# A change to a kernel

A Trainium2 kernel in raw Bass. Each change is traced through the code before it is run; then its result is given, and at the end why.

## The inputs

From the reference program:

~~~python
kernel_name = 'mk_seq_preln_d2_jaxref_r8_21b268'
~~~

The reference program's inputs, by name, type and shape:

~~~text
L0_attn_token_embeddings: float32 [8, 512, 128]
L0_attn_splat_positions: float32 [64, 128]
L0_attn_splat_log_scales: float32 [64]
L0_attn_splat_amplitudes: float32 [64]
L0_attn_Wv: float32 [128, 128]
L0_attn_Wo: float32 [128, 128]
L0_ffn_weight: float32 [128, 128]
L0_ffn_ln_gamma: float32 [128]
L0_ffn_ln_beta: float32 [128]
L1_attn_Wqa: float32 [128, 64]
L1_attn_Wqb: float32 [64, 128]
L1_attn_Wkva: float32 [128, 32]
L1_attn_Wkvb: float32 [32, 64]
L1_attn_Wout: float32 [128, 128]
L1_attn_bout: float32 [128]
L1_ffn_w_router: float32 [16, 128]
L1_ffn_gate_up_proj: float32 [16, 128, 512]
L1_ffn_down_proj: float32 [16, 256, 128]
L1_ffn_w_gate: float32 [256, 128]
L1_ffn_w_up: float32 [256, 128]
L1_ffn_w_down: float32 [128, 256]
~~~

## The kernel

This version passes the check below. Parts that the changes do not touch are left out, as marked.

~~~python
from contextlib import ExitStack
import numpy as np
import concourse.bass as bass
from concourse import mybir
F32, BF16 = mybir.dt.float32, mybir.dt.bfloat16
I32, U32 = mybir.dt.int32, mybir.dt.uint32
ALU = mybir.AluOpType
ACT = mybir.ActivationFunctionType
AX = mybir.AxisListType.X
REDUCE_ADD, REDUCE_MAX = bass.bass_isa.ReduceOp.add, bass.bass_isa.ReduceOp.max
P = 128
B, T = 8, 512
TILES = T // P
NSPLAT = 64
H, KVH, HD = 16, 4, 8
GRP = H // KVH
QC, KC = H * HD, KVH * HD
RC = QC + KC
NE, FE = 16, 256
# ... lines 20 to 23 left out
ROW = 2 * P + 1
NOBODY = B * T
SLOTS = B * T // P + NE - 1
OUT_R = 8
FULL = (SLOTS - 2) // OUT_R
LANES, AHEAD, BEHIND = 4, 4, 10
MAX_UNITS, SCORE_UNITS = [], []
for pieces in ([(3, 0, 0, 512)], [(3, 1, 0, 512)], [(0, 0, 0, 128), (2, 0, 128, 384)], [(0, 1, 0, 128), (2, 1, 128, 384)],
               [(1, 0, 0, 256), (1, 1, 256, 256)]):
    MAX_UNITS += [(0, pieces), (1, pieces)]
for pieces in ([(0, 0, 0, 512)], [(0, 1, 0, 512)], [(1, 0, 0, 384), (3, 0, 384, 128)], [(1, 1, 0, 384), (3, 1, 384, 128)],
               [(2, 0, 0, 256), (2, 1, 256, 256)]):
    SCORE_UNITS += [(1, pieces), (0, pieces)]
UNITS = len(SCORE_UNITS)
HALF = P // 2
SHIFT_ROW = 48
SPLITS = ((0, 0), (1, 0), (2, 0), (0, 1), (1, 1), (0, 2))
RUNS = ((0, 3), (3, 2), (5, 1))
AV_ORDER = [0, 1, 3, 2]
AV_NEEDS = {0: 4, 1: 8, 3: 8, 2: 10}
MAX_BANKS, SC_BANKS = 3, 2
W_RING = UNITS
PLAN = {(0, 1): [('SPLITA', 1)],
# ... lines 47 to 55 stand in the diff
 (1, 9): [('UP0', -1)],
 (2, 0): [('ROUTER', -1)],
 (2, 1): [('CT', 0)],
 (2, 4): [('GATE1', -1)],
 (2, 5): [('UP1', -1)],
 (2, 6): [('AVT', 0)],
 (2, 7): [('T2', 2)],
 (2, 9): [('QKV0', 2)],
 (3, 0): [('RANK', -1)],
 (3, 3): [('QKV1', 2)],
 (3, 4): [('DOWN', -1), ('CT', 1)]}
DVE_STEPS = {'AVT': [('AVT', 0)],
 'DOWN': [('DOWN', 3)],
 'GATE0': [('GATE0', 0)],
 'GATE1': [('GATE1', 0)],
 'OUTP': [('OUTP', 0), ('STATS3A', 1), ('STATS3B', 2)],
 'QKV0': [('QKV0C', 0), ('QKV0S', 0)],
 'QKV1': [('QKV1C', 0), ('QKV1S', 0)],
 'RANK': [('RANK0', 0), ('RANK1', 1), ('RANK2', 1), ('RANK3', 4)],
 'ROUTER': [('ROUTER0', 1), ('ROUTER1', 1), ('ROUTER2', 3), ('ROUTER3', 4), ('ROUTER4', 6), ('EXPERT_IN', 7)],
 'UP0': [('UP0', 0)],
 'UP1': [('UP1', 0)],
 'Y': [('Y', 0), ('STATS2A', 0), ('STATS2B', 2)]}
ACT_STEPS = {'CT': [('CT', 0)],
 'GATE0': [('GATE0', 0)],
 'GATE1': [('GATE1', 0)],
 'OT': [('OT', 0)],
 'QKV0': [('HIGH', 3), ('MID', 3)],
 'QKV1': [('HIGH', 1), ('MID', 5)],
 'ROUTER': [('ROUTER', 2)],
 'SPLITA': [('SPLITA', 0)],
 'SPLITB': [('SPLITB', 0)],
 'T2': [('T2', 0)],
 'T3': [('T3', 0)]}
POOL_STEPS = {'OUTP': [('NORM3', 8)],
 'QKV0': [('ADD', 1), ('REST', 3), ('LOW', 4)],
 'QKV1': [('ADD', 0), ('REST', 1), ('LOW', 3)],
 'ROUTER': [('EXPERT_IN', 4)],
# ... lines 94 to 100 stand in the diff
    out, n = {}, {"pre": 0, "post": 0}
    for kv in range(KVH):
        for u in range(UNITS):
            for name, off in PLAN.get((kv, u), ()):
                if (off < 0 and not prev) or (off > 0 and not nxt):
                    continue
                bank = "pre" if name in PRE_PIECES else "post"
                out.setdefault((kv, u), []).append((name, off, n[bank]))
                n[bank] += 1
    return out, n
def steps_of(order, steps):
    out = {}
    for (kv, u), pieces in order.items():
        for name, off, n in pieces:
            for step, delay in steps.get(name, ()):
                out.setdefault(divmod(kv * UNITS + u + delay, UNITS), []).append((step, name, off, n))
    return out
PRE_USES, POST_USES = plan(True, True)[1]["pre"], plan(True, True)[1]["post"]
HEAD = [("Y", 0), ("T2", 0), ("QKV0", 0), ("QKV1", 0), ("Y", 1), ("SPLITA", 0), ("SPLITB", 0),
        ("T2", 1), ("QKV0", 1), ("QKV1", 1)]
HEAD_MAX = {("T2", 1): range(0, 4), ("QKV0", 1): range(4, UNITS)}
SELECT_AT = {("SPLITB", 0): 0, ("T2", 1): 1, ("QKV0", 1): 2, ("QKV1", 1): 3}
HEAD_USES = len(HEAD) + 1
# ... lines 124 to 130 stand in the diff
    return b // 2 + b % 2
def rows_copied(item):
    kv, i = divmod(item, 3)
    if kv == 0:
        return (1, None, 2)[i]
    return 4 * kv - 2 + (1, 3, 4)[i]
def pre_use(b, n):
    return HEAD_USES + (n if isinstance(b, int) and b == 0 else FIRST_PRE + PRE_USES * (b - 1) + n)
def post_use(b, n):
    return n if isinstance(b, int) and b == 0 else FIRST_POST + POST_USES * (b - 1) + n
def tail_use(name):
    same = [x for x in TAIL if (x in PRE_PIECES) == (name in PRE_PIECES)]
    first = pre_use(B - 1, plan(True, False)[1]["pre"]) if name in PRE_PIECES else post_use(B, 0) + 1
    return first + same.index(name)
def bank_uses(name, b, kv=None):
    if isinstance(b, int) and (name, b) in HEAD:
        return HEAD.index((name, b)) + 1
    if name == "CT" and kv == 0 and isinstance(b, int) and b == 0:
        return HEAD_USES
    if name in TAIL and isinstance(b, int) and b == B - 1:
        return tail_use(name) + 1
    off = {0: 1, None: None}.get(kv, 0) if name == "CT" else next(o for v in PLAN.values() for p, o in v if p == name)
    body = b - off
    order, _ = plan(not isinstance(body, int) or body > 0, not isinstance(body, int) or body < B - 1)
    n = next(n for (slot, u), v in order.items() for p, o, n in v if p == name and (kv is None or CT_OF[slot] == kv))
    return (pre_use if name in PRE_PIECES else post_use)(body, n) + 1
# ... lines 157 to 184 left out
def build(nc, ins, out):
    ctx = ExitStack()
    with ctx:
# ... lines 188 to 196 left out
        xres = sb("xres", [P, B + 1, TILES, P])
# ... lines 198 to 204 left out
        two = range(2)
# ... lines 206 to 210 left out
        before = sb("before", [P, P], BF16)
# ... lines 212 to 233 left out
        down_t = sb("down_t", [P, 2, P])
# ... lines 235 to 281 left out
        top, pri = sb("top", [P, TILES, NE]), sb("pri", [P, TILES])
        onehot = sb("onehot", [P, TILES + 1, NE], BF16)
        place, place_s = sb("place", [P, TILES, NE]), sb("place_s", [P, TILES])
        place_i = [sb(f"place_i{i}", [P, TILES], U32) for i in two]
        th, sg = sb("th", [P, T]), sb("sg", [P, T])
        hid = sb("hid", [P, 2, T])
        rows = [sb(f"rows{i}", [P, TILES, ROW]) for i in two]
        pad_rows = sb("pad_rows", [P, ROW])
        cnt, cnt_i, ntile_i = sb("cnt", [P, NE]), sb("cnt_i", [P, NE], I32), sb("ntile_i", [P, NE], I32)
        ntile, ends = sb("ntile", [P, NE]), sb("ends", [P, NE])
        slot_no = sb("slot_no", [P, 1])
        ended, s_tmp = sb("ended", [P, NE]), sb("s_tmp", [P, NE])
        s_val = sb("s_val", [P, 6])
        s_tab, s_row = sb("s_tab", [P, 2]), sb("s_row", [2, P], I32)
        base_i = sb("base_i", [1, NE], I32)
        slot = [expert_tile([P, ROW]) for i in range(OUT_R)]
        d_xt = [expert_tile([P, P]) for i in two]
        d_th = [expert_tile([P, FE]) for i in two]
        d_h = [expert_tile([P, FE]) for i in two]
        d_ht = [expert_tile([P, FE]) for i in two]
        d_out = [expert_tile([P, P]) for i in range(OUT_R)]
        last_th, last_sg = w_ring[0:2], w_ring[2:4]
        bank = [ctx.enter_context(nc.psum_tensor(f"bank{i}", [P, T], F32)) for i in range(8)]
        MAXB, SCB, AVB, PREB, POSTB = bank[0:3], bank[3:5], bank[5], bank[6], bank[7]
        SELB = bank[3:6] + bank[7:8]
        XTB, D2B, EGB, OB, ZTB = bank[0:2], bank[2], bank[3], bank[4:6], bank[6:8]
        GT_AT = TILES * NSPLAT
        M_AT = GT_AT + NSPLAT
        names = """w_p w_small w_ffn w_attn w_moe w_rope w_experts
            const_pool const_dve ident_ready s_dve s_act s_pe1 s_copy1 s_pe2 s_copy2 beta_part wq_ready
            x_loaded0 x_loaded1 x_loaded2 x_loaded3
            a_stats a_rstd a_mid a_xn a_xt_ps a_xt a_d2_ps a_d2 a_e_ps a_e a_gt_ps a_gt a_et a_m_ps a_m a_o_ps a_den a_x1
            a_stats2 a_rstd2 a_zn a_zt_ps a_zt a_zmax zlim_part zlim_row zlim_one zlim_all zlim
            pre_full pre_free post_full post_free
            zclip x2 arg2 arg3 a_arg a_arg2 xbias rstd2 centred2 xn2_ready rope_mul v_ready rope_add part_hi rest_lo part_mid part_lo
            sel_zero sel_ready first_ps first_rows first_keys parts_stored0 parts_stored1 parts_loaded0 parts_loaded1
# ... lines 318 to 324 stand in the diff
        block = ctx.enter_context(nc.Block())
        @block.sync
        def _(sp):
            load = lambda dst, src, sm: sp.dma_start(dst, src).then_inc(s[sm], 16)
            for q in lanes:
                load(xres[:, q], x_d[q], f"x_loaded{q}")
            load(w_in["p"][:], ins["p"], "w_p")
            with nc.allow_non_contiguous_dma(reason="columns of one value for each partition"):
                load(logs[:], ins["logs"].rearrange("(p a) -> p a", a=1), "w_small")
                load(amp[:], ins["amp"].rearrange("(p a) -> p a", a=1), "w_small")
                load(gamma_c[:], ins["gamma"].rearrange("(p a) -> p a", a=1), "w_small")
                load(beta_c[:], ins["beta"].rearrange("(p a) -> p a", a=1), "w_small")
            for n in ("wv", "wo"):
                load(w_in[n][:], ins[n], "w_attn")
            load(w_in["wffn"][:], ins["wffn"], "w_ffn")
            for n in ("wqa", "wqb", "wkva", "wkvb"):
                load(w_in[n][:], ins[n], "w_attn")
            load(w_in["bout"][:], ins["bout"].rearrange("(a f) -> a f", a=1), "w_attn")
            load(w_in["router"][:], ins["router"], "w_moe")
            load(w_in["wg"][:], ins["wg"].rearrange("(c p) f -> p c f", p=P), "w_moe")
            load(w_in["wu"][:], ins["wu"].rearrange("(c p) f -> p c f", p=P), "w_moe")
            load(w_in["wd"][:], ins["wd"], "w_moe")
            for q in lanes:
                sp.wait_ge(s[f"x_loaded{q}"], 16)
                load(xres[:, LANES + q], x_d[LANES + q], f"x_loaded{q}")
# ... lines 350 to 357 left out
            sp.wait_ge(s["pad_ready"], 1)
            sp.dma_start(rows_d[NE * CAP:NE * CAP + P, :], pad_rows[:]).then_inc(s["pads_sent"], 16)
            sp.wait_ge(s["const_pool"], 20)
            def parts_to_rows(b, par, past):
                sp.wait_ge(s["pre_free"], bank_uses("SPLITB", b))
# ... lines 363 to 376 left out
            def shift_to_rows(b, par, kv, groups):
                g = kv % 2
                sp.wait_ge(s["pre_free"], bank_uses("CT", b, kv))
# ... lines 380 to 401 left out
            sp.wait_ge(s["table"], 1)
            for e in range(PADS_SP):
                end = sp.value_load(base_i[0:1, e:e + 1], min_val=0, max_val=NE * CAP)
                sp.dma_start(rows_d[bass.ds(end, P), :], pad_rows[:]).then_inc(s["pads_sent"], 16)
            for i in two:
                sp.wait_ge(s[f"rows_sent{i}"], 16 * TILES * B // 2)
            sp.wait_ge(s["pads_sent"], 16 * (NE + 1))
            sp.wait_ge(s["table_ready"], 1)
# ... lines 410 to 424 left out
        def _(pool):
# ... lines 426 to 459 left out
            def centre1(b):
                if b >= 3:
                    pool.wait_ge(s["a_gt_ps"], b - 2)
                g.tensor_tensor(a_xn[b % 3][:], xres[:, b], wide(f_rs[:, b, 2]), ALU.add).then_inc(s["a_mid"], 1)
# ... lines 464 to 478 left out
            def res(b):
                return xres[:, b] if isinstance(b, int) else xres[:, bass.ds(b, 1)].rearrange("p a j f -> p (a j) f")
            def norm2(b):
                pool.wait_ge(s["arg2"], 2 * b + 2)
                root(rs2[:, 1], rs2[:, 0], "rstd2")
                g.tensor_tensor(xn2[:], res(b), wide(rs2[:, 2]), ALU.add).then_inc(s["centred2"], 1)
# ... lines 485 to 487 left out
            def norm3(b):
# ... lines 489 to 492 left out
                g.tensor_tensor(xn3[:], res(b), wide(rs3[:, 2]), ALU.add).then_inc(s["centred3"], 1)
# ... lines 494 to 496 left out
            def expert_in(b, par, past):
# ... lines 498 to 500 left out
                g.tensor_tensor(rows[par][:, :, 0:P], xn3[:], wide(score[:, 1]), ALU.mult).then_inc(s["expert_in"], 1)
            def values(b, par, n):
                pool.wait_ge(s["pre_free"], n)
                if not isinstance(b, int) or b >= 2:
                    pool.wait_ge(s["av_ps"], 4 * KVH * (b - 1))
                for e in two:
                    dst = vv[par][:].rearrange("p j (a e) c -> p (j a) e c", e=2)[:, :, e, 16 * e:16 * e + HD]
                    g.tensor_copy(dst, v_next[:].rearrange("p j (a e d) -> p (j a) e d", e=2, d=HD)[:, :, e]).then_inc(s["v_ready"], 1)
            def xbias(b):
                pool.wait_ge(s["centred2"], b + 1)
                xb = res(b)
                g.tensor_tensor(xb, xb, bout_rows[:].unsqueeze(1).to_broadcast([P, TILES, P]), ALU.add)\
                 .then_inc(s["xbias"], 1)
            def add(b, hf):
                if not isinstance(b, int) or 2 * b + hf:
                    pool.wait_ge(s["rest_lo"], 2 * b + hf)
                pool.wait_ge(s["rope_mul"], 6 * b + 3 * hf + 3)
                g.tensor_tensor(rot[:], rot_c[:], rot_s[:], ALU.add).then_inc(s["rope_add"], 1)
            def part_rest(b, hf):
                if not isinstance(b, int) or 2 * b + hf:
                    pool.wait_ge(s["part_lo"], 2 * b + hf)
                pool.wait_ge(s["part_hi"], 2 * b + hf + 1)
                g.tensor_tensor(rest[:], rot[:], parts[:, 2 * hf:2 * hf + 2, :, 0], ALU.subtract).then_inc(s["rest_lo"], 1)
            def part_low(b, hf):
                pool.wait_ge(s["part_mid"], 2 * b + hf + 1)
# ... lines 526 to 533 stand in the diff
                    g.tensor_tensor(idle_pool[:, 0:1], idle_pool[:, 1:2], idle_pool[:, 1:2], ALU.add)
                g.indirect_dma_start(rows_d, bass.IndirectOffsetOnAxis(place_i[par][:, j:j + 1], 0), rows[par][:, j, :],
                                     None, bounds_check=NE * CAP - 1, oob_is_err=False)\
                 .then_inc(s[f"rows_sent{par}"], 16)
            for b in two:
                norm2(b)
                xbias(b)
                for hf in two:
                    add(b, hf)
                    part_rest(b, hf)
                    part_low(b, hf)
                if b == 0:
                    values(0, 0, HEAD.index(("QKV1", 0)) + 1)
            def body(b, par, past, prev=True, nxt=True):
                steps = steps_of(plan(prev, nxt)[0], POOL_STEPS)
                before_prev = past + par - 1 if not isinstance(past, int) or prev else 0
                for kv in range(KVH):
                    for u in range(UNITS):
                        if (kv, u) in SCATTER_AT and b >= 2:
                            down_scatter(b - 2, par, SCATTER_AT[kv, u])
                        if (kv, u) == VALUES_AT and nxt:
                            values(b + 1, 1 - par, bank_uses("QKV1", b + 1))
                        for step, name, off, _ in steps.get((kv, u), ()):
# ... lines 557 to 564 left out
                            else:
                                {"ADD": add, "REST": part_rest, "LOW": part_low}[step](b + 2, int(name[3]))
# ... lines 567 to 588 left out
        def _(act):
# ... lines 590 to 605 left out
            for dst, src in ((wvt[:], bank[0][:, 0:128]), (splat_t[:], bank[0][:, 128:192]),
                             (wqat[:], bank[0][0:64, 192:320]), (wkvat[:], bank[0][0:32, 320:448]),
                             (router_t[:], bank[0][:, 448:464]), (gate_t[:], bank[1][:, 0:256]),
                             (up_t[:], bank[1][:, 256:512]), (down_t[:], bank[2][:, 0:256].rearrange("p (c f) -> p c f", c=2))):
# ... lines 610 to 633 left out
            def centre_z(b):
# ... lines 635 to 637 left out
                for j in range(TILES):
                    a.activation(a_zn[b % 2][:, j], xres[:, b, j], ACT.Identity, bias=a_rs[:, b, 3, j:j + 1], scale=a_rs[:, b, 1, j:j + 1])\
# ... lines 640 to 647 left out
            def t2(b, n):
                act.wait_ge(s["pre_full"], n + 1)
                a.copy(xt2[:], PREB[:]).then_inc(s["pre_free"], 1)
            def high(b, hf):
                act.wait_ge(s["rope_add"], 2 * b + hf + 1)
                if hf == 0 and (not isinstance(b, int) or b > 0):
                    act.wait_ge(s["pre_full"], bank_uses("SPLITB", b - 1))
# ... lines 655 to 658 left out
            def split_a(b, n, par, past):
# ... lines 660 to 662 left out
                a.copy(qt[:, 0:2], PREB[:].bitcast(BF16).rearrange("p (c t) -> p c t", c=2)).then_inc(s["pre_free"], 1)
            def split_b(b, n):
                act.wait_ge(s["pre_full"], n + 1)
                both = PREB[:].bitcast(BF16)
                a.copy(qt[:, 2], both[:, 0:T])
                a.copy(kt[:], both[0:3 * KC, T:2 * T]).then_inc(s["pre_free"], 1)
            def ct(gb, kv, n, groups):
                act.wait_ge(s["pre_full"], n + 1)
                act.wait_ge(s[f"shift_loaded{kv % 2}"], 32 * groups)
                a.copy(shift_t[kv % 2][:], PREB[:].bitcast(BF16)[0:2 * GRP * TILES, 0:P]).then_inc(s["pre_free"], 1)
            def ot(b, n):
                act.wait_ge(s["post_full"], n + 1)
                a.copy(o_t[:], POSTB[:]).then_inc(s["post_free"], 1)
            def t3(b, n):
                act.wait_ge(s["post_full"], n + 1)
                a.copy(xt3[:], POSTB[:]).then_inc(s["post_free"], 1)
# ... lines 679 to 681 left out
            def gate(b, n, hf):
                act.wait_ge(s["post_full"], n + 1)
                a.activation(th[:], POSTB[:], ACT.Tanh, scale=0.5).then_inc(s["tanh_g"], 1)
            def av_copy(b, pair):
                act.wait_ge(s["av_ps"], 4 * (KVH * b + 2 * pair + 2))
                a.copy(av_sb[pair][:], AVB[:]).then_inc(s["av_copied"], 1)
# ... lines 688 to 720 left out
            def body(b, par, past, prev=True, nxt=True):
                steps = steps_of(plan(prev, nxt)[0], ACT_STEPS)
                for kv in range(KVH):
                    for u in range(UNITS):
# ... lines 725 to 748 left out
                        if u == AV_COPY_AT and kv == 2:
                            av_copy(b, 0)
                        if u == AV_COPY_AT and kv == 0 and prev:
# ... lines 752 to 758 left out
            for name in TAIL:
                n = tail_use(name)
# ... lines 761 to 766 left out
            for hf in two:
                act.wait_ge(s["last_inner"], 2 * hf + 1)
                a.activation(last_th[hf][:], bank[2 * hf][:], ACT.Tanh, scale=0.5).then_inc(s["tanh_g"], 1)
            act.wait_ge(s["table"], 1)
            for e in range(PADS_SP, NE):
                end = act.value_load(base_i[0:1, e:e + 1], min_val=0, max_val=NE * CAP)
                a.dma_start(rows_d[bass.ds(end, P), :], pad_rows[:]).then_inc(s["pads_sent"], 16)
# ... lines 774 to 800 left out
        def _(dve):
# ... lines 802 to 821 left out
            v.tensor_reduce(small_s(3), squares[:], AX, ALU.add).then_inc(s["s_dve"], 1)
# ... lines 823 to 827 left out
            v.tensor_reduce(small[:, 8:9], w_in["wffn"][:], AX, ALU.add, apply_absolute_value=True).then_inc(s["beta_part"], 1)
# ... lines 829 to 834 left out
            def res(b):
                if isinstance(b, int):
                    return lambda j: xres[:, b, j]
                return lambda j: xres[:, bass.ds(b, 1), j].rearrange("p a f -> p (a f)")
            def front(b):
# ... lines 840 to 842 left out
                v.tensor_scalar(f_rs[:, b, 0], f_mv[:, b, :, 1], LN_EPS, None, ALU.add).then_inc(s["a_arg"], 1)
                v.tensor_scalar(f_rs[:, b, 2], f_mv[:, b, :, 0], -1.0, None, ALU.mult).then_inc(s["a_arg"], 1)
            def tables():
                dve.wait_ge(s["s_copy2"], 5)
                v.tensor_scalar(small[:, 10:11], small[:, 9:10], 1.0 / (P * P), EPS_BETA, ALU.mult, ALU.add).then_inc(s["wq_ready"], 1)
# ... lines 848 to 859 left out
                v.memset(xres[:, B], 1.0).then_inc(s["const_dve"], 1)
# ... lines 861 to 866 left out
                v.tensor_copy(pad_rows[:, 2 * P:ROW].bitcast(I32), s_val[:, 1:2].bitcast(I32)).then_inc(s["pad_ready"], 1)
                dve.wait_ge(s["s_dve"], 10)
                v.tensor_copy(e_base[:], e_start[:]).then_inc(s["s_dve"], 1)
            def distance(b):
                dve.wait_ge(s["a_d2_ps"], b + 1)
                v.tensor_scalar(a_et[b % 3], D2B[0:NSPLAT, :], small_s(2), 0.0, ALU.add, ALU.min).then_inc(s["a_d2"], 1)
# ... lines 873 to 877 left out
            def attended(b, h):
# ... lines 879 to 881 left out
                v.tensor_scalar(den[:, 0, 2 * h:2 * h + 2], o[:, :, P], EPS_SPLAT, None, ALU.add).then_inc(s["a_den"], 1)
# ... lines 883 to 885 left out
                for j in two:
                    xb = res(b)(2 * h + j)
                    v.scalar_tensor_tensor(xb, o[:, j, 0:P], den[:, 1, 2 * h + j:2 * h + j + 1], xb, ALU.mult, ALU.add)\
                     .then_inc(s["a_x1"], 1)
            def stats_z(b):
# ... lines 891 to 893 left out
                v.tensor_scalar(a_rs[:, b, 0], a_mv[:, b, :, 1], 1.0 + FFN_LN_EPS, LN_EPS * FFN_LN_EPS, ALU.mult, ALU.add)\
# ... lines 895 to 930 left out
            def y(b, n):
                dve.wait_ge(s["pre_full"], n + 1)
                xb = xres[:, b] if isinstance(b, int) else xres[:, bass.ds(b, 1)].rearrange("p a j f -> p (a j) f")
                v.scalar_tensor_tensor(xb, PREB[:].rearrange("p (j f) -> p j f", j=TILES), small[:, 5:6], xb, ALU.mult, ALU.add)\
                 .then_inc(s["pre_free"], 1)
            def stats2(b, half):
                if half == 0:
                    dve.wait_ge(s["pre_free"], bank_uses("Y", b))
# ... lines 939 to 942 left out
                v.tensor_scalar(rs2[:, 0], mv2[:, :, 1], LN_EPS, None, ALU.add).then_inc(s["arg2"], 1)
                v.tensor_scalar(rs2[:, 2], mv2[:, :, 0], -1.0, None, ALU.mult).then_inc(s["arg2"], 1)
            def qkv(b, n, hf, part):
# ... lines 946 to 948 left out
                o = PREB[:, 0:2 * (RC + KC)].rearrange("p (j f) -> p j f", j=2)
# ... lines 950 to 985 left out
            def avt(b, par, pair, n):
                dve.wait_ge(s["post_full"], n + 1)
                o = POSTB[:].rearrange("p (j h c) -> p j h c", j=TILES, h=2 * GRP)
                v.reciprocal(rden[:], o[:, :, :, HD]).then_inc(s["o_rden"], 1)
                dve.wait_ge(s["o_rden"], 2 * b + pair + 1)
                v.tensor_tensor(o_tok[par][:, :, HALF * pair:HALF * (pair + 1)].rearrange("p j (h d) -> p j h d", h=2 * GRP),
                                o[:, :, :, 0:HD], rden[:].unsqueeze(3).to_broadcast([P, TILES, 2 * GRP, HD]), ALU.mult)\
                 .then_inc(s["post_free"], 1)
            def outp(b, n):
                dve.wait_ge(s["post_full"], n + 1)
                dve.wait_ge(s["xbias"], b + 1)
                xb = xres[:, b] if isinstance(b, int) else xres[:, bass.ds(b, 1)].rearrange("p a j f -> p (a j) f")
                v.tensor_tensor(xb, POSTB[:].rearrange("p (j f) -> p j f", j=TILES), xb, ALU.add).then_inc(s["post_free"], 1)
            def stats3(b, half):
                if half == 0:
                    dve.wait_ge(s["post_free"], bank_uses("OUTP", b))
# ... lines 1002 to 1005 left out
                v.tensor_scalar(rs3[:, 0], mv3[:, :, 1], LN_EPS, None, ALU.add).then_inc(s["arg3"], 1)
                v.tensor_scalar(rs3[:, 2], mv3[:, :, 0], -1.0, None, ALU.mult).then_inc(s["arg3"], 1)
            def router(b, n, part):
                lg = POSTB[:, 0:TILES * NE].rearrange("p (j e) -> p j e", j=TILES)
# ... lines 1010 to 1013 left out
                elif part == 1:
                    dve.wait_ge(s["route"], 5 * b + 1)
                    v.tensor_tensor(top[:], lg, wide(lmax[:]), ALU.is_ge).then_inc(s["post_free"], 1)
                elif part == 2:
                    dve.wait_ge(s["post_free"], n + 1)
# ... lines 1019 to 1026 left out
            def expert_in(b, par, past):
                dve.wait_ge(s["score_tanh"], b + 1)
                v.tensor_scalar(score[:, 1], score[:, 0], 0.5, 0.5, ALU.mult, ALU.add).then_inc(s["route"], 1)
                dve.wait_ge(s[f"rows_sent{par}"], 16 * TILES * past)
                num = token_no[:, b] if isinstance(b, int) else token_no[:, bass.ds(b, 1)].rearrange("p a j -> p (a j)")
                v.tensor_copy(rows[par][:, :, 2 * P].bitcast(I32), num).then_inc(s["numbered"], 1)
            def gate(b, n, hf):
                if hf:
                    dve.wait_ge(s["pre_free"], bank_uses("UP0", b))
                dve.wait_ge(s["tanh_g"], 2 * b + hf + 1)
                v.scalar_tensor_tensor(sg[:], th[:], 1.0, POSTB[:], ALU.add, ALU.mult).then_inc(s["post_free"], 1)
            def up(b, n, hf):
                dve.wait_ge(s["post_free"], bank_uses(f"GATE{hf}", b))
                dve.wait_ge(s["pre_full"], n + 1)
                v.tensor_tensor(hid[:, hf], sg[:], PREB[:], ALU.mult).then_inc(s["pre_free"], 1)
            def rank(b, par, n, part):
                if part == 0:
                    dve.wait_ge(s["post_full"], n + 1)
                    r = POSTB[:, 0:TILES * NE].rearrange("p (j e) -> p j e", j=TILES)
                    v.tensor_tensor(place[:], r, e_base[:].unsqueeze(1).to_broadcast([P, TILES, NE]), ALU.add)\
                     .then_inc(s["place_ready"], 1)
                elif part == 1:
                    dve.wait_ge(s["place_ready"], 4 * b + 1)
                    v.tensor_tensor(e_base[:], POSTB[:, TILES * NE:(TILES + 1) * NE], e_base[:], ALU.add)\
                     .then_inc(s["post_free"], 1)
                    v.tensor_tensor(place[:], place[:], onehot[:, 0:TILES], ALU.mult).then_inc(s["place_ready"], 1)
                elif part == 2:
                    dve.wait_ge(s["place_ready"], 4 * b + 2)
                    v.tensor_reduce(place_s[:], place[:], AX, ALU.add).then_inc(s["place_ready"], 1)
# ... lines 1056 to 1058 left out
            def carry(b, par, n):
                dve.wait_ge(s["post_full"], n + 1)
                xb = xres[:, b] if isinstance(b, int) else xres[:, bass.ds(b, 1)].rearrange("p a j f -> p (a j) f")
                v.scalar_tensor_tensor(rows[par][:, :, P:2 * P], POSTB[:].rearrange("p (j f) -> p j f", j=TILES), 0.5, xb,
                                       ALU.mult, ALU.add).then_inc(s["post_free"], 1)
            for n, (name, b) in enumerate(HEAD):
                if name == "Y":
# ... lines 1066 to 1083 left out
            def body(b, par, past, prev=True, nxt=True):
                steps = steps_of(plan(prev, nxt)[0], DVE_STEPS)
                before_prev = past + par - 1 if not isinstance(past, int) or prev else 0
                for kv in range(KVH):
                    for u in range(UNITS):
# ... lines 1089 to 1093 left out
                        for name, _, off, n in steps.get((kv, u), ()):
                            pre, post = pre_use(b, n), post_use(b, n)
                            if name == "Y":
# ... lines 1097 to 1117 left out
                            elif name == "DOWN":
                                carry(b - 1, 1 - par, post)
                        if (kv, u) == CLIP_AT and nxt:
# ... lines 1121 to 1127 left out
            for name in TAIL:
                n = tail_use(name)
                if name == "OUTP":
# ... lines 1131 to 1136 left out
                    for j in range(TILES):
                        last = v.tensor_scalar(xn3[:, j], xres[:, B - 1, j], rs3[:, 2, j:j + 1], rs3[:, 1, j:j + 1], ALU.add, ALU.mult)
                    last.then_inc(s["xn3_ready"], 1)
                elif name == "ROUTER":
                    for part in range(5):
                        router(B - 1, n, part)
                    expert_in(B - 1, 1, B // 2 - 1)
                elif name == "RANK":
                    rank(B - 1, 1, n, 0)
                    rank(B - 1, 1, n, 1)
                    dve.wait_ge(s["post_free"], n + 1)
                    v.tensor_copy(base_i[:], e_base[0:1, :]).then_inc(s["table"], 1)
                    rank(B - 1, 1, n, 2)
                    rank(B - 1, 1, n, 3)
            for hf in two:
                dve.wait_ge(s["tanh_g"], 2 * B - 1 + hf)
                v.scalar_tensor_tensor(last_sg[hf][:], last_th[hf][:], 1.0, bank[2 * hf][:], ALU.add, ALU.mult).then_inc(s["last_sg"], 1)
                dve.wait_ge(s["last_sg"], hf + 1)
                dve.wait_ge(s["last_inner"], 2 * hf + 2)
                v.tensor_tensor(hid[:, hf], last_sg[hf][:], bank[2 * hf + 1][:], ALU.mult).then_inc(s["last_hid"], 1)
            v.tensor_tensor(cnt[:], e_base[:], e_start[:], ALU.subtract).then_inc(s["table"], 1)
            dve.wait_ge(s["table"], 2)
            v.tensor_scalar(cnt_i[:], cnt[:], float(P - 1), None, ALU.add).then_inc(s["table"], 1)
            dve.wait_ge(s["table"], 3)
            v.tensor_scalar(ntile_i[:], cnt_i[:], P.bit_length() - 1, None, ALU.logical_shift_right).then_inc(s["table"], 1)
            dve.wait_ge(s["table"], 4)
# ... lines 1163 to 1180 stand in the diff
            dve.wait_ge(s["table"], 14)
            v.tensor_scalar(s_tab[:, 0:1], s_val[:, 4:5], float(NE * CAP), None, ALU.min).then_inc(s["table"], 1)
            dve.wait_ge(s["table_ps"], 1)
            v.tensor_copy(s_row[:], bank[4][0:2, 0:P]).then_inc(s["table_ready"], 1)
            def d_step(n, r):
                p = r % 2
                dve.wait_ge(s["d_tanh"], n + 1)
                v.scalar_tensor_tensor(d_th[p][:], d_th[p][:], 1.0, bank[2 + p][:, 0:FE], ALU.add, ALU.mult)\
                 .then_inc(s["d_sg"], 1)
                dve.wait_ge(s["d_sg"], n + 1)
                if not isinstance(n, int) or n >= 2:
                    dve.wait_ge(s["d_ht_ps"], n - 1)
                v.tensor_tensor(d_h[p][:], d_th[p][:], bank[2 + p][:, FE:2 * FE], ALU.mult).then_inc(s["d_hid"], 1)
            def d_output(n, r, past):
                dve.wait_ge(s["d_dn_ps"], n + 1)
                dve.wait_ge(s[f"out_sent{r}"], 16 * past)
                dve.wait_ge(s[f"slot_in{r}"], 16 * past + 16)
                v.scalar_tensor_tensor(d_out[r][:], bank[6 + r % 2][:, 0:P], 0.5, slot[r][:, P:2 * P], ALU.mult, ALU.add)\
                 .then_inc(s["d_out_ready"], 1)
            def d_slot(n, r, past):
                if not isinstance(n, int) or n + 1 < SLOTS:
# ... lines 1202 to 1215 left out
        def _(pe):
            t = nc.tensor
            mm = lambda o, l, r, start=True, stop=True: t.matmul(o, l, r, start=start, stop=stop)
# ... lines 1219 to 1235 left out
            mm(bank[3][:, 0:128], wvt[:], w_in["wo"][:]).then_inc(s["s_pe2"], 1)
            mm(bank[3][:, 128:256], wqat[:], w_in["wqb"][:]).then_inc(s["s_pe2"], 1)
            mm(bank[3][:, 256:288], wkvat[:], kv_cols[:, :, 0]).then_inc(s["s_pe2"], 1)
            mm(bank[3][:, 288:320], wkvat[:], kv_cols[:, :, 1]).then_inc(s["s_pe2"], 1)
            mm(bank[3][:, 320:384], ones[0:NSPLAT, :], diag_a[:]).then_inc(s["s_pe2"], 1)
            mm(bank[3][:, 384:512], ones[0:1, :], w_in["bout"][:]).then_inc(s["s_pe2"], 1)
            pe.wait_ge(s["beta_part"], 1)
            mm(bank[2][:, 256:257], ones[:], small[:, 8:9]).then_inc(s["s_pe2"], 1)
            pe.wait_ge(s["s_copy2"], 5)
            def keep_warm(n, at=0):
                for _ in range(n):
                    mm(bank[at][:], identb[:], zt[:, B, 0:2 * P].bitcast(BF16))
            def turn_tiles(dst, src, idn=None):
                for j in range(TILES):
                    last = t.transpose(dst[:, P * j:P * j + P], src(j), ident[:])
                return last
# ... lines 1252 to 1254 left out
            def distance(b):
# ... lines 1256 to 1258 left out
                mm(D2B[0:NSPLAT, :], splat_t[:], a_xt[b % 2][:], stop=False)
                pe.wait_ge(s["a_xt"], 2 * b + 2)
                mm(D2B[0:NSPLAT, :], a_rows[:], a_sq[b % 2][:], start=False).then_inc(s["a_d2_ps"], 1)
            def turn_e(b):
# ... lines 1263 to 1265 left out
                mm(EGB[:, 0:NSPLAT], a_et[b % 3][:, 0:P], ident[0:NSPLAT, 0:NSPLAT])
                for j in range(1, TILES):
                    last = t.transpose(EGB[:, NSPLAT * j:NSPLAT * j + NSPLAT], a_et[b % 3][:, P * j:P * j + P], ident[0:NSPLAT, 0:NSPLAT])
                last.then_inc(s["a_e_ps"], 1)
            def gather(b):
                pe.wait_ge(s["a_e"], b + 1)
                for j in range(TILES):
                    last = mm(EGB[:, GT_AT:M_AT], a_xn[b % 3][:, j], a_e[b % 2][:, j], j == 0, j == TILES - 1)
                last.then_inc(s["a_gt_ps"], 1)
            def mix(b):
                pe.wait_ge(s["a_gt"], b + 1)
                mm(EGB[0:NSPLAT, M_AT:M_AT + P], a_gt[b % 2][:], wvo[:]).then_inc(s["a_m_ps"], 1)
            def attend(b, h):
# ... lines 1279 to 1281 left out
                for j in two:
                    tile = 2 * h + j
                    last = mm(OB[h][:, (P + 1) * j:(P + 1) * (j + 1)], a_et[b % 3][:, P * tile:P * tile + P], a_m[b % 2][:])
                last.then_inc(s["a_o_ps"], 1)
# ... lines 1286 to 1312 left out
            mm(EGB[:, 0:1], ones[0:1, :], zlim[0:1, 1:2]).then_inc(s["zlim_all"], 1)
# ... lines 1314 to 1319 left out
            def post_bank(n):
                if not isinstance(n, int) or n > 0:
                    pe.wait_ge(s["post_free"], n)
            def y(b, n):
                pre_bank(n)
                pe.wait_ge(s["zclip"], b + 1)
                for j in range(TILES):
                    last = mm(PREB[:, P * j:P * j + P], zc[:, P * j:P * j + P], wq[:])
                last.then_inc(s["pre_full"], 1)
            def t2(b, n):
                pre_bank(n)
                pe.wait_ge(s["xn2_ready"], b + 1)
                turn_tiles(PREB, lambda j: xn2[:, j]).then_inc(s["pre_full"], 1)
            def qkv(b, n, hf):
                pre_bank(n)
                for j in two:
                    c = P * (2 * hf + j)
                    last = mm(PREB[:, (RC + KC) * j:(RC + KC) * (j + 1)], xt2[:, c:c + P], wqkv[:])
                last.then_inc(s["pre_full"], 1)
            def split_a(b, n):
                pre_bank(n)
                pe.wait_ge(s["part_lo"], 2 * b + 2)
                both = PREB[:].bitcast(BF16)
                for c in two:
                    for j in range(TILES):
                        last = t.transpose(both[:, T * c + P * j:T * c + P * j + P], parts[:, j, 0:QC, c], identb[:])
                last.then_inc(s["pre_full"], 1)
            def split_b(b, n):
                pre_bank(n)
                both = PREB[:].bitcast(BF16)
                for j in range(TILES):
                    t.transpose(both[:, P * j:P * j + P], parts[:, j, 0:QC, 2], identb[:])
                for j in range(TILES):
                    last = t.transpose(both[0:3 * KC, T + P * j:T + P * j + P], parts[:, j, QC:RC].rearrange("p k c -> p (k c)"), identb[:])
                last.then_inc(s["pre_full"], 1)
            def ct(gb, kv, n):
                pre_bank(n)
                pe.wait_ge(s["shift_split"], 2 * (KVH * gb + kv) + 2)
                t.transpose(PREB[:].bitcast(BF16)[0:2 * GRP * TILES, 0:P], shift[kv % 2][:].rearrange("p r c n -> p (r c n)"), identb[:])\
                 .then_inc(s["pre_full"], 1)
            def avt(b, pair, n):
                post_bank(n)
                pe.wait_ge(s["av_copied"], 2 * b + pair + 1)
                turn_tiles(POSTB, lambda j: av_sb[pair][:, P * j:P * j + P]).then_inc(s["post_full"], 1)
            def ot(b, par, n):
                post_bank(n)
                turn_tiles(POSTB, lambda j: o_tok[par][:, j]).then_inc(s["post_full"], 1)
            def outp(b, n):
                post_bank(n)
                for j in range(TILES):
                    last = mm(POSTB[:, P * j:P * j + P], o_t[:, P * j:P * j + P], w_in["wout"][:])
                last.then_inc(s["post_full"], 1)
            def t3(b, n):
                post_bank(n)
                pe.wait_ge(s["xn3_ready"], b + 1)
                turn_tiles(POSTB, lambda j: xn3[:, j]).then_inc(s["post_full"], 1)
            def router(b, n):
                post_bank(n)
                for j in range(TILES):
                    last = mm(POSTB[:, NE * j:NE * j + NE], xt3[:, P * j:P * j + P], router_t[:])
                last.then_inc(s["post_full"], 1)
            def inner(b, n, w, hf, pre=False):
                (pre_bank if pre else post_bank)(n)
                mm((PREB if pre else POSTB)[:], w[:, P * hf:P * hf + P], xt3[:]).then_inc(s["pre_full" if pre else "post_full"], 1)
            def rank(b, n):
# ... lines 1385 to 1387 left out
                mm(POSTB[:, 0:(TILES + 1) * NE], before[:], hot, True, False)
                for k in range(1, TILES + 1):
                    last = mm(POSTB[:, NE * k:(TILES + 1) * NE], onesb[:], hot[:, 0:NE * (TILES + 1 - k)], False, k == TILES)
                last.then_inc(s["post_full"], 1)
            def down_shared(b, n):
                post_bank(n)
                pe.wait_ge(s["pre_free"], bank_uses("UP1", b))
                down_products()
            def down_products():
                for j in range(TILES):
                    for c in two:
                        last = mm(POSTB[:, P * j:P * j + P], hid[:, c, P * j:P * j + P], down_t[:, c], c == 0, c == 1)
                last.then_inc(s["post_full"], 1)
            def last_inner(i, w, hf):
                mm(bank[i][:], w[:, P * hf:P * hf + P], xt3[:]).then_inc(s["last_inner"], 1)
# ... lines 1403 to 1418 left out
            def max_piece(b, par, kv, u, i):
# ... lines 1420 to 1422 left out
                mm(o[:, at:at + n], q8[par][HALF * r:HALF * r + SHIFT_ROW, 2 * kv + j, P * qtile:P * qtile + P],
                   k8[par][HALF * r:HALF * r + SHIFT_ROW, kv, 0:n], i == 0, False)
            def max_mask(b, kv, u, part):
                r, pieces = MAX_UNITS[u]
                half, o = slice(HALF * r, HALF * r + HALF), diagonal(MAXB[max_bank(b, kv, u)], [at + n - P for _, _, at, n in pieces])
                if part == 0:
                    mm(o, (pick if r else identb)[half], over(causal[2 if r else 0][half], pieces), False, False)
                else:
                    mm(o[:, :, HALF:P], (identb if r else pick)[half], over(causal[0 if r else 1][half, HALF:P], pieces), False, True)\
# ... lines 1432 to 1441 left out
            def score_piece(b, par, kv, u, i):
# ... lines 1443 to 1445 left out
                rows = slice(HALF * r, HALF * r + SHIFT_ROW + 2)
                mm(o[:, at:at + n], k8[par][rows, kv, P * ktile:P * ktile + P], q8[par][rows, 2 * kv + j, P * ktile:T], i == 0, False)
            def score_mask(b, kv, u, part):
                r, pieces = SCORE_UNITS[u]
                half, o = slice(HALF * r, HALF * r + HALF), diagonal(bank[score_bank(b, kv, u)], [at for _, _, at, _ in pieces])
                if part == 0:
                    mm(o[:, :, 0:HALF], (pick if r else identb)[half], over(causal_t[2 if r else 0][half, 0:HALF], pieces), False, False)
                else:
                    mm(o, (identb if r else pick)[half], over(causal_t[0 if r else 1][half], pieces), False, True).then_inc(s["score_ps"], 1)
# ... lines 1455 to 1475 left out
            def av(b, par, kv, ktile):
# ... lines 1477 to 1483 left out
                for u, (r, pieces) in enumerate(SCORE_UNITS):
                    for k, j, at, n in pieces:
                        if k == ktile:
                            c = 32 * (2 * j + r)
                            last = t.matmul(AVB[c:c + 32, P * ktile:T], vv[par][:, ktile, kv], w_ring[u][:, at:at + n],
                                            start=kv % 2 == 0 and ktile == AV_ORDER[0], stop=kv % 2 == 1 and ktile == AV_ORDER[-1])
                last.then_inc(s["av_ps"], 1)
            def select(kv):
# ... lines 1492 to 1495 left out
                for i in range(3):
# ... lines 1497 to 1502 left out
                    if i == 1:
                        last = mm(o, sel_k[:, kv], kt[:])
                    else:
                        half = slice(HALF * (j // 4), HALF * (j // 4) + HALF)
                        for c in range(3):
                            last = mm(o, sel_q[half, j % 4, c], qt[half, c], c == 0, c == 2)
                    last.then_inc(s["first_ps"], 1)
            for n, (name, b) in enumerate(HEAD):
                keep_warm(WARM_HEAD.get((name, b), 0))
                {"Y": y, "T2": t2, "SPLITA": split_a, "SPLITB": split_b}[name](b, n) if name[0] != "Q" else qkv(b, n, int(name[3]))
# ... lines 1513 to 1519 left out
            def body(b, par, past, prev=True, nxt=True):
                order, _ = plan(prev, nxt)
                for kv in range(KVH):
                    for u in range(UNITS):
                        for name, off, n in order.get((kv, u), ()):
                            pre, post = pre_use(b, n), post_use(b, n)
                            if name == "Y":
# ... lines 1527 to 1553 left out
                            elif name == "DOWN":
# ... lines 1555 to 1570 left out
            body(B - 1, 1, B // 2 - 1, nxt=False)
            for ktile in AV_ORDER[1:]:
                av(B - 1, 1, KVH - 1, ktile)
            avt(B - 1, 1, post_use(B, 0))
            for name in TAIL:
                n = tail_use(name)
                if name == "OT":
                    ot(B - 1, 1, n)
                elif name == "OUTP":
                    outp(B - 1, n)
                    pe.wait_ge(s["max_done"], KVH * UNITS * B)
                    keep_warm(WARM_NORM)
                elif name == "T3":
                    t3(B - 1, n)
                elif name == "ROUTER":
                    router(B - 1, n)
                    last_inner(0, gate_t, 0)
                    last_inner(1, up_t, 0)
                elif name == "RANK":
                    rank(B - 1, n)
                    last_inner(2, gate_t, 1)
                    last_inner(3, up_t, 1)
# ... lines 1593 to 1604 stand in the diff
                t.transpose(bank[r % 2][:, 0:P], slot[r % OUT_R][:, 0:P], ident[:]).then_inc(s["d_xt_ps"], 1)
            def d_gate_up(n, r, e):
                pe.wait_ge(s["d_xt_ready"], n + 1)
                mm(bank[2 + r % 2][:], d_xt[r % 2][:], gate_up[:, bass.ds(e, 1)].rearrange("p a f -> p (a f)"))\
                  .then_inc(s["d_gu_ps"], 1)
            def d_turn_inner(n, r):
                pe.wait_ge(s["d_hid"], n + 1)
                for c in two:
                    last = t.transpose(bank[4 + r % 2][:, P * c:P * c + P], d_h[r % 2][:, P * c:P * c + P], ident[:])
                last.then_inc(s["d_ht_ps"], 1)
            def d_down(n, r, e):
                pe.wait_ge(s["d_ht_ready"], n + 1)
                if not isinstance(n, int) or n >= 2:
                    pe.wait_ge(s["d_out_ready"], n - 1)
                for c in two:
                    last = mm(bank[6 + r % 2][:, 0:P], d_ht[r % 2][:, P * c:P * c + P],
                              down[:, bass.ds(e, 1), c].rearrange("p a f -> p (a f)"), c == 0, c == 1)
                last.then_inc(s["d_dn_ps"], 1)
            numbers = {}
            def expert(n):
                if n not in numbers:
                    numbers[n] = pe.value_load(s_row[1:2, n:n + 1], min_val=0, max_val=NE - 1)
# ... lines 1627 to 1671 left out
~~~

## The check

Each version is built for the chip and then run in the instruction-level simulator with its race detector on. The run must end, and the outputs must be finite and agree with the reference within bounds. A version can fail by a data race, a semaphore race, a deadlock, NaN or inf, wrong values, a read of memory that it has not written, or a refusal by the build. The simulator fills memory that was never written with NaN and refuses most reads of bytes that still belong to an earlier tile.

## Change 1, to the kernel above

~~~diff
--- before.py
+++ after.py
@@ -47,9 +47,9 @@
  (0, 2): [('CT', 0)],
  (0, 3): [('SPLITB', 1)],
  (0, 5): [('AVT', -1)],
+ (0, 6): [('Y', 2)],
  (0, 8): [('OT', -1)],
  (0, 9): [('OUTP', -1)],
- (1, 3): [('Y', 2)],
  (1, 5): [('CT', 0)],
  (1, 7): [('T3', -1)],
  (1, 8): [('GATE0', -1)],
@@ -94,7 +94,7 @@
  'Y': [('NORM2', 5), ('XBIAS', 11)]}
 SCATTER_AT = {(0, 2): 0, (0, 5): 1, (0, 8): 2, (1, 1): 3}
 AV_AT = {9: [(0, 0)], 1: [(1, 1), (1, 3)], 3: [(1, 2)]}
-AV_COPY_AT, CLIP_AT, VALUES_AT = 3, (0, 6), (0, 4)
+AV_COPY_AT, CLIP_AT, VALUES_AT = 3, (0, 2), (0, 4)
 PRE_PIECES = ("Y", "T2", "QKV0", "QKV1", "SPLITA", "SPLITB", "CT", "UP0", "UP1")
 CT_OF = {0: 1, 1: 2, 2: 3, 3: 0}
 def plan(prev, nxt):
@@ -124,7 +124,7 @@
 FIRST_PRE, FIRST_POST = plan(False, True)[1]["pre"], plan(False, True)[1]["post"]
 TAIL = ["OT", "OUTP", "T3", "ROUTER", "RANK", "DOWN"]
 PADS_SP = 9
-WARM_NORM, WARM_SLOT = 16, 24
+WARM_NORM, WARM_SLOT = 16, 28
 WARM_HEAD = {("Y", 0): 3, ("T2", 0): 22, ("QKV0", 0): 2, ("QKV1", 0): 4, ("Y", 1): 6, ("SPLITA", 0): 11, ("SPLITB", 0): 4}
 WARM_SELECT = 4
 def stores(b):
@@ -318,7 +318,7 @@
             max_ps max_done max_joined shift_split shift_loaded0 shift_loaded1
             score_ps exp_done av_ps av_copied o_rden stats3 rstd3 centred3 xn3_ready
             route score_tanh expert_in tanh_g place_ready numbered
-            rows_sent0 rows_sent1 pads_sent pad_ready table table_ps table_ready last_inner last_sg last_hid
+            rows_sent0 rows_sent1 pads_sent pad_ready table table_ps table_ready last_inner last_sg last_hid last_down last_rows
             slot_in0 slot_in1 slot_in2 slot_in3 slot_in4 slot_in5 slot_in6 slot_in7 d_xt_ps d_xt_ready d_gu_ps d_tanh d_sg d_hid d_ht_ps d_ht_ready d_dn_ps
             d_out_ready out_sent0 out_sent1 out_sent2 out_sent3 out_sent4 out_sent5 out_sent6 out_sent7""".split()
         s = {n: sem(n) for n in names}
@@ -526,8 +526,11 @@
                 g.tensor_tensor(parts[:, 2 * hf:2 * hf + 2, :, 2], rest[:], parts[:, 2 * hf:2 * hf + 2, :, 1], ALU.subtract)\
                  .then_inc(s["part_lo"], 1)
             def down_scatter(b, par, j):
+                if b == B - 1:
+                    pool.wait_ge(s["last_rows"], j + 1)
+                elif j == 0:
+                    pool.wait_ge(s["post_free"], bank_uses("DOWN", b))
                 if j == 0:
-                    pool.wait_ge(s["post_free"], bank_uses("DOWN", b))
                     pool.wait_ge(s["expert_in"], b + 1)
                     pool.wait_ge(s["numbered"], b + 1)
                     pool.wait_ge(s["place_ready"], 4 * b + 4)
@@ -1163,18 +1166,25 @@
             v.tensor_copy(ntile[:], ntile_i[:]).then_inc(s["table"], 1)
             dve.wait_ge(s["table"], 5)
             v.tensor_tensor_scan(ends[:], ones[:, 0:NE], ntile[:], 0.0, ALU.mult, ALU.add).then_inc(s["table"], 1)
-            carry(B - 1, 1, tail_use("DOWN"))
+            def last_carry(j):
+                dve.wait_ge(s["last_down"], j + 1)
+                v.scalar_tensor_tensor(rows[1][:, j, P:2 * P], POSTB[:, P * j:P * j + P], 0.5, xres[:, B - 1, j],
+                                       ALU.mult, ALU.add).then_inc(s["last_rows"], 1)
+            last_carry(0)
             dve.wait_ge(s["table"], 6)
             v.tensor_scalar(ended[:], ends[:], slot_no[:, 0:1], None, ALU.is_le).then_inc(s["table"], 1)
+            last_carry(1)
             dve.wait_ge(s["table"], 7)
             v.tensor_reduce(s_val[:, 0:1], ended[:], AX, ALU.add).then_inc(s["table"], 1)
             v.tensor_tensor(s_tmp[:], ended[:], ntile[:], ALU.mult).then_inc(s["table"], 1)
+            last_carry(2)
             dve.wait_ge(s["table"], 9)
             v.tensor_reduce(s_val[:, 1:2], s_tmp[:], AX, ALU.add).then_inc(s["table"], 1)
             v.tensor_scalar(s_tab[:, 1:2], s_val[:, 0:1], float(NE - 1), None, ALU.min).then_inc(s["table"], 1)
             dve.wait_ge(s["table"], 11)
             v.tensor_tensor(s_val[:, 2:3], slot_no[:], s_val[:, 1:2], ALU.subtract).then_inc(s["table"], 1)
             v.tensor_scalar(s_val[:, 3:4], s_val[:, 0:1], float(CAP), None, ALU.mult).then_inc(s["table"], 1)
+            last_carry(3)
             dve.wait_ge(s["table"], 13)
             v.scalar_tensor_tensor(s_val[:, 4:5], s_val[:, 2:3], float(P), s_val[:, 3:4], ALU.mult, ALU.add)\
              .then_inc(s["table"], 1)
@@ -1593,12 +1603,15 @@
                 elif name == "DOWN":
                     post_bank(n)
                     pe.wait_ge(s["last_hid"], 2)
-                    down_products()
+                    for j in range(TILES):
+                        for c in two:
+                            last = mm(POSTB[:, P * j:P * j + P], hid[:, c, P * j:P * j + P], down_t[:, c], c == 0, c == 1)
+                        last.then_inc(s["last_down"], 1)
             pe.wait_ge(s["table"], 15)
             t.transpose(bank[4][0:2, 0:P], s_tab[:], ident[:]).then_inc(s["table_ps"], 1)
             pe.wait_ge(s["table_ready"], 1)
             keep_warm(WARM_SLOT)
-            pe.wait_ge(s["post_free"], tail_use("DOWN") + 1)
+            pe.wait_ge(s["last_rows"], TILES)
             pe.wait_ge(s["w_experts"], 32)
             def d_turn(n, r, past):
                 pe.wait_ge(s[f"slot_in{r % OUT_R}"], 16 * (past + r // OUT_R) + 16)
~~~

### Trace

1. The hunks in order.
 - PLAN: `('Y', 2)` moves from slot (1,3) to (0,6). This touches PREB, `pre_full`, `pre_free`, `zc`, `xres`, and the derived STATS2A/B, NORM2 and XBIAS slots.
 - `CLIP_AT` goes from (0,6) to (0,2), which touches `zc` and `zclip`.
 - `WARM_SLOT` goes from 24 to 28, adding idle matmuls into bank 0.
 - Names: semaphores `last_down` and `last_rows` are added.
 - `down_scatter`: for block 7 each j waits on `last_rows`. Other blocks keep the `post_free` wait at j = 0.
 - DVE tail: one `carry` becomes four `last_carry(j)`, reading POSTB 128 columns at a time and writing `rows[1][:, j, P:2P]`.
 - PE tail: `down_products()` becomes an inline loop with `last_down` incremented after each j. The later `post_free` wait becomes `last_rows >= 4`.

2. Does the moved Y break the PREB chain? In kv 0 the PREB order is now ..., CT (0,2), SPLITB (0,3), Y (0,6), then CT at (1,5). PE runs `pre_bank(n)` before Y, with n renumbered by `plan`. For a middle body, Y's n is one above SPLITB's, so it needs SPLITB's copy `a.copy(kt[:], both[0:3 * KC, T:2 * T]).then_inc(s["pre_free"], 1)`. DVE waits `pre_full >= n + 1`, then adds into `xres` and increments `pre_free`. Readers use `bank_uses`, which recomputes from the same PLAN. No use was crossed except slots (0,7) to (1,2), which hold no PREB piece. The numbering closes.

3. Is `zc` written before Y reads it? `clip` now runs at (0,2), four units before (0,6), and PE has `pe.wait_ge(s["zclip"], b + 1)`. The earlier reader of `zc` is Y of the preceding block, at (0,6) of the preceding body or in HEAD, about a whole body earlier. The lines of `clip` itself, within 895 to 930, are left out, so their own wait cannot be quoted. The distance in slots is the same as before: four units ahead of Y was (0,9) against (1,3), and the former clip at (0,6) stood seven ahead.

4. That last count needs correcting: (0,6) to (1,3) is seven units, and (0,2) to (0,6) is four. The lead shrinks, but `zclip` orders it whatever the lead is.

5. The derived steps. STATS2A falls at (0,6) and STATS2B at (0,8). NORM2 falls at (1,1) and XBIAS at (1,7), since 6 + 5 = 11 and 6 + 11 = 17. `norm2` waits `arg2 >= 2b + 2`, and `xbias` waits `centred2 >= b + 1`. T2, which reads `xn2`, stays at (2,7) behind `xn2_ready`. XBIAS for block b+2 and NORM3 for b-1 share Pool slot (1,7): different `xres` blocks, and neither produces what the other needs. Could Pool stop at (1,1) on something that DVE does only after a Pool step? NORM2 needs STATS2B, whose chain goes back to Y and clip, both earlier on their queues. The scatter at (1,1) needs block b-2 only. No printed cycle appears.

6. `WARM_SLOT` matmuls overwrite bank 0 after `table_ready`. The last readers of bank 0 are ACT's tanh and DVE's `last_sg`, and PE has already passed `last_hid >= 2`, which needs both. This place is quiet.

7. Does anything still need the dropped `post_free` and `post_full` increments? The old last `carry` gave `post_free` its final count. Its consumers were `down_scatter` with b = 7, now on `last_rows`, and PE's final wait, also on `last_rows`. The printed lines show no other tail user. Nothing waits for ever: PE emits four `last_down`, DVE emits four `last_rows`, and DVE's table steps 6 to 14 do not wait on PE between the carries except through `last_down`. Each threshold is met by one engine's increments in queue order.

8. Pool's scatter of block 7: trip j waits `last_rows >= j + 1`, which covers `rows[1][:, j, P:2P]`. Columns 0:P and 2P are covered at j = 0 by `expert_in` and `numbered`, and `place_i` by `place_ready`. Rewriting `rows[1]` was allowed by `rows_sent1` in `expert_in`, earlier on DVE. Operands are legal: one PSUM tensor, one SBUF tensor, fp32 output to SBUF.

9. POSTB during the four trips is `bank[7]`, 512 fp32 columns, which is one whole 2 KiB bank. PE's queue after `last_hid >= 2`:
 - j = 0: matmuls c = 0, 1 into columns 0:128, then `last_down` = 1.
 - j = 1: matmuls into 128:256, with no wait in front, then `last_down` = 2.
 - j = 2 and 3 likewise, into 256:384 and 384:512.

 DVE's first trip is `dve.wait_ge(s["last_down"], j + 1)` with j = 0, so it is free at `last_down` = 1. It then reads `POSTB[:, 0:128]` on 128 partitions. What keeps PE's j = 1, 2, 3 writes away from that read? PE's next wait after the loop is `table >= 15`. Inside the loop nothing refers to DVE, so the read and the writes are unordered.

10. Do disjoint columns excuse it? The Trainium skill's PSUM page says that a TensorE write and a VectorE read on the same bank and 32-partition quadrant at once raise a collision, even at disjoint columns, and that guarding must go by bank and quadrant. All four quadrants and the same bank are shared here. The old code waited for one `post_full` after all eight matmuls, so the bank was quiet when `carry` read it.

11. Could DVE be too late to meet PE? After its second `last_hid`, DVE runs `cnt`, `cnt_i`, `ntile_i`, `ntile` and the scan, then `last_carry(0)`. PE starts its eight fp32 products on that same `last_hid`. That is timing, not order: no semaphore requires PE's trips 1 to 3 to be over. For j = 3 the read is safe, as all writes precede `last_down` = 4. For j = 0, 1, 2 it is not ordered.

12. Do the new `start` flags harm values? Trip j = 1 with c == 0 clears the bank's written bits, not its data, and group 0 is complete by then. The sums stay right, so value corruption by accumulation is excluded. `d_down` into bank 7 comes after `last_rows >= 4`, so that reuse is ordered.

13. Weighing: the schedule move and the semaphore counts hold on the printed lines. The one fault is DVE reading bank 7 for tiles 0 to 2 while PE may be writing the later tiles of the same bank, with no edge between them. No earlier failure shows. The forecast is a PSUM bank conflict reported as a data race in the tail. The doubt left is whether the detector objects to disjoint columns of one bank.

Verdict before the run: it fails with a data race (chance of passing: 27 in 100).

### Result

The version failed with a data race.

~~~text
PsumBankConflict: PSUM bank conflict (core 0): DVE READ(bank7) and the earlier PE WRITE(bank7) both use PSUM bank 7, partitions 0-31, and nothing orders them: the earlier instruction is PE instruction #3732 and engine DVE is only synchronized with PE instructions through #3726.
Prior Instruction I-11372 :  PE Matmult out=[dt.float32@bank7_set+384:[[512, 128], [1, 128]]] in=[dt.float32@down_t_set+128:[[256, 128], [1, 128]], dt.float32@hid_set+896:[[1024, 128], [1, 128]]] start_tensor_calc=False stop_tensor_calc=True tile_size=(128, 128) tile_position=(0, 0)  update:S[last_down]++1
Current Instruction I-5959 : DVE TensorScalarPtr wait:S[last_down]>=1 out=[dt.float32@rows1_set+128:[[1028, 128], [1, 128]]] in=[dt.float32@bank7_set:[[512, 128], [1, 128]], 0.5, dt.float32@xres_set+3584:[[4608, 128], [1, 128]]] op0=AluOpType.mult reverse0=False op1=AluOpType.add reverse1=False apply_transpose=False is_tensor_scalar_addr=False is_scalar_tensor_tensor=True is_tensor_tensor_scan=False negate_second_output=False  update:S[last_rows]++1
~~~

## Trying a fix

Steps 9 and 10 found it. PE #3726 is tile 0's final product; #3732 is tile 3's (`bank7_set+384`), six later, while DVE waits only for `last_down` >= 1. One bank per tile, quiet banks 0 to 3, supplies order and keeps the early carry.

~~~diff
--- before.py
+++ after.py
@@ -1169,5 +1169,5 @@
             def last_carry(j):
                 dve.wait_ge(s["last_down"], j + 1)
-                v.scalar_tensor_tensor(rows[1][:, j, P:2 * P], POSTB[:, P * j:P * j + P], 0.5, xres[:, B - 1, j],
+                v.scalar_tensor_tensor(rows[1][:, j, P:2 * P], bank[j][:, 0:P], 0.5, xres[:, B - 1, j],
                                        ALU.mult, ALU.add).then_inc(s["last_rows"], 1)
             last_carry(0)
@@ -1606,5 +1606,5 @@
                     for j in range(TILES):
                         for c in two:
-                            last = mm(POSTB[:, P * j:P * j + P], hid[:, c, P * j:P * j + P], down_t[:, c], c == 0, c == 1)
+                            last = mm(bank[j][:, 0:P], hid[:, c, P * j:P * j + P], down_t[:, c], c == 0, c == 1)
                         last.then_inc(s["last_down"], 1)
             pe.wait_ge(s["table"], 15)
~~~

Each carry reads a bank whose only two new products precede its `last_down` count. `last_hid` >= 2 already covers the tanh and DVE reads of banks 0 to 3. Bank 0's warm matmuls follow `table_ready`, and the expert loop follows `last_rows` >= 4, so later reuse is ordered. No count or allocation changes. The remaining risk is a fault beyond this point in the tail, such as in the scatters, or an omitted use of these banks; it is small. Chance of passing: 91 in 100.

The patched version passed the check.

The run confirms the order: `last_down` >= j + 1 now covers every product in the bank that `last_carry(j)` reads, so the patch cures the fault. It keeps the four early carries and scatters and adds no wait. The pass is the simulator's; the patched version was not run on a chip. The moved Y and the larger `WARM_SLOT` passed along with the rest, and no run tested either alone.

## Why change 1 failed

Rule, from the Trainium skill's PSUM page and enforced by the check: a TensorE write and a VectorE read must be ordered by bank × quadrant; disjoint columns do not excuse them. Before the change, `carry` waited for `post_full`, raised only after the eighth product.

A chip is exposed too: the page reports a collision error and wrong reads. Whether the two would overlap in time was not run; DVE does several operations first.

The trace in hindsight. Steps 9 and 10 decided it.

Step 3 is false where it says "The distance in slots is the same as before": the lead was seven units, (0,6) to (1,3), and is now four, (0,2) to (0,6). Step 4 corrected it. Step 12 calls the `start` flags new, but `down_products` already passed the same `c == 0, c == 1`; its finding on the sums stands. Recounted and right: step 5's (1,1) and (1,7), and the eight matmuls, two for each of four tiles.

The result settles step 13's doubt: the detector does object to disjoint columns. Step 3 noted that the clip lines are left out; the patched version keeps that schedule move and passes, in the simulator only.

To carry over. When one completion signal for a whole PSUM bank is split into per-tile signals, check whether the producer is still writing other columns of that bank when the first consumer is released; either the signal must come after all the producer's writes to that bank and quadrant, or the producer must wait for the consumer before it writes there again, or the tiles must lie in different banks or quadrants.
